# A change to a kernel

A Trainium2 kernel in raw Bass. Each change is traced through the code before it is run; then its result is given, and at the end why.

## The inputs

From the reference program:

~~~python
kernel_name = 'mk_gps_d4_gnn_r32_3acf6d'
~~~

The reference program's inputs, by name, type and shape:

~~~text
x: float32 [3125, 256]
src: int32 [50000]
dst: int32 [50000]
edge_weight: float32 [50000]
node_vec: float32 [3125]
L0_gnn_weight: float32 [256, 256]
L0_gnn_bias: float32 [256]
L0_mix_Wq: float32 [256, 256]
L0_mix_bq: float32 [256]
L0_mix_Wk: float32 [256, 256]
L0_mix_bk: float32 [256]
L0_mix_Wv: float32 [256, 256]
L0_mix_bv: float32 [256]
L0_mix_Wo: float32 [256, 256]
L0_mix_bo: float32 [256]
L0_mix_W1: float32 [256, 1024]
L0_mix_b1: float32 [1024]
L0_mix_W2: float32 [1024, 256]
L0_mix_b2: float32 [256]
L0_mix_ln1_g: float32 [256]
L0_mix_ln1_b: float32 [256]
L0_mix_ln2_g: float32 [256]
L0_mix_ln2_b: float32 [256]
L0_ffn_Wr: float32 [256, 8]
L0_ffn_br: float32 [8]
L0_ffn_W1: float32 [8, 256, 256]
L0_ffn_b1: float32 [8, 256]
L0_ffn_g1: float32 [8, 256]
L0_ffn_be1: float32 [8, 256]
L0_ffn_m1: float32 [8, 256]
L0_ffn_v1: float32 [8, 256]
L0_ffn_W2: float32 [8, 256, 256]
L0_ffn_b2: float32 [8, 256]
L0_ffn_g2: float32 [8, 256]
L0_ffn_be2: float32 [8, 256]
L0_ffn_m2: float32 [8, 256]
L0_ffn_v2: float32 [8, 256]
L0_ffn_Wo: float32 [8, 256, 256]
L0_ffn_bo: float32 [8, 256]
L1_gnn_W1: float32 [512, 256]
L1_gnn_a_src1: float32 [1, 4, 128]
L1_gnn_a_dst1: float32 [1, 4, 128]
L1_gnn_b1: float32 [512]
L1_gnn_W2: float32 [256, 512]
L1_gnn_a_src2: float32 [1, 1, 256]
L1_gnn_a_dst2: float32 [1, 1, 256]
L1_gnn_b2: float32 [256]
L1_mix_kln_weight: float32 [8, 1, 32]
L1_mix_kln_bias: float32 [8, 1, 32]
L1_mix_vln_weight: float32 [8, 1, 32]
L1_mix_vln_bias: float32 [8, 1, 32]
L1_ffn_Wr: float32 [256, 8]
L1_ffn_W1s: float32 [256, 1024]
L1_ffn_b1s: float32 [1024]
L1_ffn_W2s: float32 [1024, 256]
L1_ffn_b2s: float32 [256]
L1_ffn_W1p: float32 [8, 256, 1024]
L1_ffn_b1p: float32 [8, 1024]
L1_ffn_W2p: float32 [8, 1024, 256]
L1_ffn_b2p: float32 [8, 256]
L2_gnn_W1: float32 [256, 256]
L2_gnn_a_src1: float32 [4, 64]
L2_gnn_a_dst1: float32 [4, 64]
L2_gnn_b1: float32 [256]
L2_gnn_W2: float32 [256, 256]
L2_gnn_a_src2: float32 [1, 256]
L2_gnn_a_dst2: float32 [1, 256]
L2_gnn_b2: float32 [256]
L2_mix_t: float32 [4]
L2_mix_w_qkv: float32 [256, 384]
L2_mix_mem_kv: float32 [2, 4, 32, 4]
L2_mix_w_out: float32 [128, 256]
L2_mix_b_out: float32 [256]
L2_mix_g_out: float32 [256]
L2_mix_g_pre: float32 [256]
L2_ffn_attention_mask: float32 [8, 1, 1, 128]
L2_ffn_wr: float32 [256, 1]
L2_ffn_br: float32 [1]
L2_ffn_w1: float32 [256, 1024]
L2_ffn_b1: float32 [1024]
L2_ffn_w2: float32 [1024, 256]
L2_ffn_b2: float32 [256]
L3_gnn_gat_w: float32 [256, 256]
L3_gnn_gat_a_src: float32 [4, 64]
L3_gnn_gat_a_tgt: float32 [4, 64]
L3_gnn_gat_b: float32 [256]
L3_gnn_ln_local_g: float32 [256]
L3_gnn_ln_local_b: float32 [256]
L3_gnn_ln_global_g: float32 [256]
L3_gnn_ln_global_b: float32 [256]
L3_gnn_ln2_g: float32 [256]
L3_gnn_ln2_b: float32 [256]
L3_gnn_in_proj_w: float32 [512, 256]
L3_gnn_conv_w: float32 [256, 4]
L3_gnn_conv_b: float32 [256]
L3_gnn_x_proj_w: float32 [48, 256]
L3_gnn_dt_proj_w: float32 [256, 16]
L3_gnn_dt_proj_b: float32 [256]
L3_gnn_A_log: float32 [256, 16]
L3_gnn_D_param: float32 [256]
L3_gnn_out_proj_w: float32 [256, 256]
L3_gnn_wl: float32 [256, 256]
L3_gnn_wg: float32 [256, 256]
L3_gnn_ff1_w: float32 [512, 256]
L3_gnn_ff1_b: float32 [512]
L3_gnn_ff2_w: float32 [256, 512]
L3_gnn_ff2_b: float32 [256]
L3_mix_Wq: float32 [256, 256]
L3_mix_Wk: float32 [256, 256]
L3_mix_Wv: float32 [256, 256]
L3_mix_Wm: float32 [256, 256]
L3_mix_W1: float32 [512, 512]
L3_mix_W2: float32 [512, 256]
L3_mix_g1: float32 [256]
L3_mix_b1: float32 [256]
L3_mix_g2: float32 [256]
L3_mix_b2: float32 [256]
L3_ffn_gate_w: float32 [256, 8]
L3_ffn_gate_b: float32 [8]
L3_ffn_w1: float32 [8, 256, 1024]
L3_ffn_b1: float32 [8, 1024]
L3_ffn_w2: float32 [8, 1024, 256]
L3_ffn_b2: float32 [8, 256]
~~~

## The kernel

This version passes the check below. Parts that the changes do not touch are left out, as marked.

~~~python
from contextlib import ExitStack
import concourse.bass as bass
from concourse import mybir
from concourse.alu_op_type import AluOpType as ALU
F32 = mybir.dt.float32
BF16 = mybir.dt.bfloat16
I32 = mybir.dt.int32
ACT = mybir.ActivationFunctionType
AX = mybir.AxisListType
ts = bass.ts
N = 3125
E = 50000
D = 256
KD = D // 128
P = 125
# ... lines 16 to 18 left out
NCH = 7
NC = NCH * CW
FE = -(-E // 128)
F = -(-FE // 4) * 4
FB = 28
# ... lines 24 to 47 left out
    def sb(self, name, shape, dt=F32):
        return self.mem.enter_context(self.nc.sbuf_tensor(f"{name}_{self.n}", shape, dt))
    def sem(self, name):
        s = self.nc.alloc_semaphore(f"{name}_{self.n}")
        self.sems.append(s)
        return s
# ... lines 54 to 61 left out
    def __init__(self, eng, sem, base=0):
        self.eng, self.sem, self.base, self.n = eng, sem, base, 0
# ... lines 64 to 71 left out
def norm_cols(nc, G, src, dst, gain=None, shift=None, add=None, unbounded=False):
# ... lines 73 to 185 left out
def rms_cols(nc, G, src, dst, gain, add=None):
    with Stage(nc) as s:
# ... lines 188 to 190 left out
        sq_done, sq_sums, sum_done, root_done, steps, out_done = [
            s.sem(x) for x in ("sq", "sq_sums", "sum", "root", "steps", "out")]
        PS = G.PS
        with nc.Block() as block:
            @block.gpsimd
            def _(pool):
                for i in range(NCH):
                    if i >= 2:
                        pool.wait_ge(sum_done, i - 1)
                    pool.wait_ge(sq_done, i + 1)
                    pool.tensor_tensor(sqs[i % 2][:, :], sq[i % 2][:, 0, :], sq[i % 2][:, 1, :], ALU.add).then_inc(sq_sums, 1)
            @block.tensor
            def _(pe):
                for i in range(NCH):
                    pe.wait_ge(sq_sums, i + 1)
                    if i >= 2:
                        pe.wait_ge(root_done, i - 1)
                    pe.matmul(PS[:, i % 2, 0:CW], G.ones[:, :], sqs[i % 2][:, :], start=True, stop=True).then_inc(sum_done, 1)
# ... lines 209 to 223 left out
            def _(v):
                c = Chain(v, steps)
                for i in range(NCH):
# ... lines 227 to 230 left out
                    to = dst if add is None else tmp
# ... lines 232 to 240 left out
def dense_cols(nc, G, src, kc, w, mo, out, bias=None, func=ACT.Identity, add=None, kp=128, mp=128):
    NB = min(mo, 4)
    with Stage(nc) as s:
        W = s.sb("W", [kp, kc, mo * mp])
        B = bias if bias is not None else s.sb("B", [mp, mo])
        loaded, mm_done, out_done, zeroed = [s.sem(x) for x in ("loaded", "mm", "out", "zeroed")]
        with nc.Block() as block:
            @block.sync
            def _(sp):
                sp.dma_start(W[:, :, :], w.rearrange("(k p) m -> p k m", p=kp)).then_inc(loaded, 16)
# ... lines 251 to 271 left out
                def _(v):
                    evacuate(v, lambda i, m: v.scalar_tensor_tensor(
                        out=out[:, m, ts(i, CW)], in0=G.PS[0:mp, m % NB, 0:CW], scalar=B[:, m:m + 1],
                        in1=add[:, m, ts(i, CW)], op0=ALU.add, op1=ALU.add))
            else:
                @block.scalar
                def _(act):
                    evacuate(act, lambda i, m: act.activation(
                        out[:, m, ts(i, CW)], G.PS[0:mp, m % NB, 0:CW], func, bias=B[:, m:m + 1]))
def project_rows(nc, G, src, kc, parts, M, dst, bias=(), kp=128, mul=None, store=None):
    with Stage(nc) as s:
        W = s.sb("W", [kp, kc, M])
        B = s.sb("B", [P, M]) if bias else None
        loaded, mm_done, out_done, stored = [s.sem(x) for x in ("loaded", "mm", "out", "stored")]
        n_loads = 16 * (len(parts) + len(bias))
        with nc.Block() as block:
# ... lines 288 to 311 left out
            def _(v):
                v.sem_inc(out_done, U)
                v.wait_ge(loaded, n_loads)
                for i in range(T // U):
                    for u in range(U):
                        t = i * U + u
                        v.wait_ge(mm_done, U + t + 1)
                        to = dst[:, ts(t, 1), :].rearrange("p a m -> p (a m)")
# ... lines 320 to 326 left out
def rows_to_cols(nc, G, rows, M, dst, add=False):
    mo = M // 128
    with Stage(nc) as s:
        turned, out_done = [s.sem(x) for x in ("turned", "out")]
        with nc.Block() as block:
            @block.tensor
            def _(pe):
                pe.sem_inc(turned, U)
                for i in range(T // U):
                    for u in range(U):
                        pe.wait_ge(out_done, i * U + u + 1)
                        for m in range(mo):
                            mm = pe.transpose(G.PS[:, u, m * P:(m + 1) * P], rows[:, i * U + u, ts(m, 128)], G.ident[0:P, 0:P])
                        mm.then_inc(turned, 1)
            @block.vector
            def _(v):
# ... lines 343 to 345 left out
                for i in range(T // U):
                    for u in range(U):
                        t = i * U + u
                        v.wait_ge(turned, U + t + 1)
                        ps = G.PS[:, u, 0:mo * P].rearrange("p (m n) -> p m n", m=mo)
# ... lines 351 to 355 left out
def elu_to_cols(nc, G, rows, M, dst):
    mo = M // 128
    with Stage(nc) as s:
        low, up = [[s.sb(f"{x}{j}", [128, mo, P]) for j in range(4)] for x in ("low", "up")]
        turned, low_done, up_done, exp_done, out_done = [s.sem(x) for x in ("turned", "low", "up", "exp", "out")]
        PS = G.PS
        with nc.Block() as block:
# ... lines 363 to 372 left out
            def _(act):
                for t in range(T):
                    ps = PS[:, t % 6, 0:mo * P].rearrange("p (m n) -> p m n", m=mo)
# ... lines 376 to 398 left out
def spread_gate(nc, G, gates, n, dram):
    W = T * n
    turns = [(a, min(120, W - a)) for a in range(0, W, 120)]
    with Stage(nc) as s:
        R = s.sb("R", [128, len(turns), P])
        turned, copied, stored = [s.sem(x) for x in ("turned", "copied", "stored")]
        flat = gates.rearrange("p t e -> p (t e)")
        with nc.Block() as block:
            @block.tensor
            def _(pe):
                for j, (a, w) in enumerate(turns):
                    pe.transpose(G.PS[0:w, j, 0:P], flat[:, a:a + w], G.ident[0:P, 0:P]).then_inc(turned, 1)
            @block.vector
            def _(v):
                for j, (a, w) in enumerate(turns):
                    v.wait_ge(turned, j + 1)
                    v.tensor_copy(R[0:w, j, :], G.PS[0:w, j, 0:P]).then_inc(copied, 1)
            @block.sync
            def _(sp):
                sp.wait_ge(copied, len(turns))
                done = 0
# ... lines 420 to 439 left out
def ffn(nc, G, src, kc, w1, b1, w2, b2, F, func, out, base=None, chunks=range(NCH), weights=None, load=True, beside=Idle(), late=False):
    MH = F // 128
    with Stage(nc) as s:
# ... lines 443 to 445 left out
        Y = s.sb("Y", [128, KD, CW])
        up_done, h_done, down_done, y_done, out_done = [s.sem(x) for x in ("up", "h", "down", "y", "out")]
        with nc.Block() as block:
            @block.sync
            def _(sp):
                for k in range(kc if load else 0):
                    sp.dma_start(W1[:, k, :], w1[ts(k, 128), :]).then_inc(wt.up_here, 16)
                beside.sync(sp)
            @block.gpsimd
            def _(pool):
                beside.gpsimd(pool)
# ... lines 457 to 501 left out
            def _(v):
# ... lines 503 to 505 left out
                for i, c in enumerate(chunks):
                    if not late:
                        v.wait_ge(down_done, 4 + (i + 1) * MH)
                        for o in range(KD):
                            to = Y[:, o, :] if base is not False else out[:, o, ts(c, CW)]
# ... lines 511 to 560 left out
        stored, turned, out_done = [s.sem(x) for x in ("stored", "turned", "out")]
# ... lines 562 to 568 left out
            def _(sp):
                store(sp, 0)
                sp.wait_ge(stored, 16 * (T // U))
            @block.scalar
            def _(act):
                store(act, 1)
                act.wait_ge(stored, 16 * (T // U))
            @block.tensor
            def _(pe):
                for t in range(T):
                    if t >= 6:
                        pe.wait_ge(out_done, t - 5)
                    for m in range(KD):
                        mm = pe.transpose(G.PS[0:P, t % 6, ts(m, 128)], by_row[:, m, :, t], G.ident[:, :])
                    mm.then_inc(turned, 1)
            @block.vector
            def _(v):
                for t in range(T):
                    v.wait_ge(turned, t + 1)
                    v.tensor_copy(rows[:, t, :], G.PS[0:P, t % 6, 0:D]).then_inc(out_done, 1)
def cols_to_rows(nc, G, src, rows, kb=KD):
    with Stage(nc) as s:
        turned, out_done = [s.sem(x) for x in ("turned", "out")]
# ... lines 592 to 613 left out
        steps, ready, exp_done = [s.sem(x) for x in ("steps", "ready", "exp")]
# ... lines 615 to 626 left out
            def _(act):
                act.wait_ge(ready, 1)
                act.activation(L[:, :, :], L[:, :, :], ACT.Exp).then_inc(exp_done, 1)
def route(nc, G, L, n, top, S, put, take, gate, tile_expert):
    with Stage(nc) as s:
# ... lines 632 to 634 left out
        base, tiles, ends = s.sb("base", [P, n]), s.sb("tiles", [P, n]), s.sb("ends", [P, n])
        spare_i, kept = s.sb("spare_i", [P, T], I32), s.sb("kept", [P, T])
        NT = tile_expert.shape[1] if tile_expert is not None else n
        tile_no, tile_i, owner = s.sb("tile_no", [1, NT]), s.sb("tile_i", [1, NT], I32), s.sb("owner", [1, NT])
        steps, ready, mm_done, made = [s.sem(x) for x in ("steps", "ready", "mm", "made")]
# ... lines 640 to 642 left out
            def _(pool):
                pool.iota(spare_i[:, :], pattern=[[P, T]], base=NT * S, channel_multiplier=1).then_inc(made, 1)
                pool.iota(tile_i[:, :], pattern=[[1, NT]], base=0, channel_multiplier=0).then_inc(made, 1)
# ... lines 646 to 713 left out
            def _(pe):
                pe.wait_ge(ready, 1)
                flat = sel[:, :, :].rearrange("p t e -> p (t e)")
                pe.matmul(G.PS[0:P, 0, 0:T * n], G.upto[:, :], flat, start=True, stop=True).then_inc(mm_done, 1)
                pe.matmul(G.PS[0:P, 1, 0:T * n], G.ones[0:P, 0:P], flat, start=True, stop=True).then_inc(mm_done, 1)
class Spread(Idle):
    def __init__(self, G, s, put, top, far):
        self.G, self.put, self.top, self.far = G, put, top, far
# ... lines 722 to 724 left out
        G = self.G
# ... lines 726 to 744 left out
        self.G, self.take, self.gate, self.top, self.n_rows = G, take, gate, top, n_rows
        self.Y = [s.sb(f"expert_rows{a}", [P, T, D]) for a in range(top)]
        self.moved, self.steps = [s.sem(f"collect_moved{i}") for i in range(T // U)], s.sem("collect_steps")
# ... lines 748 to 770 left out
            def _(pe):
                r.tensor(pe)
            @block.vector
            def _(v):
                r.vector_first(v)
            @block.gpsimd
            def _(pool):
                r.gpsimd(pool)
def experts_ffn(nc, G, w1, b1, w2, b2, F, func, n, S, NT, tile_expert):
    MH, RB = F // 128, S // 128
    with Stage(nc) as s:
# ... lines 782 to 784 left out
        H, Y = s.sb("H", [128, MH, S]), [s.sb(f"Y{j}", [128, RB, D]) for j in range(2)]
# ... lines 786 to 885 left out
            def _(pool):
                r.gpsimd(pool)
            @block.vector
            def _(v):
                r.vector_first(v)
                for i in range(T // U):
                    r.add_up(v, i)
        rows_to_cols(nc, G, r.Y[0], D, G.xT, add=True)
def routed_ffn(nc, G, I, wr, br, experts, n, top, func, S, shared=None):
# ... lines 895 to 919 left out
def bn_ffn(nc, G, I, out, n_exp=8):
    names = ["W1", "W2", "Wo"]
    w = [I["L0_ffn_" + x] for x in names]
    with Stage(nc) as s:
# ... lines 924 to 930 left out
        Y = s.sb("Y", [128, KD, CW])
        steps, ready, root = [s.sem(x) for x in ("steps", "ready", "root")]
        loaded, gate_here = [[s.sem(f"{x}{j}") for j in range(2)] for x in ("loaded", "gate_here")]
        up_done, h_done, y_mm, y_done, out_done, exp_done, cur_done = [
            s.sem(x) for x in ("up", "h", "ymm", "y", "out", "expert", "cur")]
        V = lambda x: G.small("L0_ffn_" + x)
        with nc.Block() as block:
# ... lines 938 to 947 left out
            def _(pool):
                for r in range(n_exp // 2):
                    for j in range(2):
# ... lines 951 to 954 left out
                        pool.dma_start(g_sb[j][:, :], bass.AP(row.tensor, row.offset, [[0, 128], [1, NC]])).then_inc(gate_here[j], 16)
# ... lines 956 to 1030 left out
class Ranking(Idle):
    def __init__(self, G, s, key, dst):
        self.G, self.key, self.dst = G, key, dst
        self.row, self.junk = s.sb("row", [P, N]), s.sb("junk", [P, N])
        self.part, self.turned_key = s.sb("part", [P, 4, T]), s.sb("turned_key", [T, P])
        self.turned, self.copied, self.stored, self.loaded, self.cleared, self.done = [s.sem("rank_" + x) for x in (
# ... lines 1037 to 1069 left out
        G = self.G
# ... lines 1071 to 1079 left out
        turned, copied, spread, steps = [s.sem(x) for x in ("turned", "copied", "spread", "steps")]
        with nc.Block() as block:
            @block.tensor
            def _(pe):
                pe.transpose(G.PS[0:T, 0, 0:P], gate, G.ident[0:P, 0:P]).then_inc(turned, 1)
                pe.wait_ge(copied, 1)
                for t in range(T):
                    pe.matmul(G.PS[:, 1 + t // 4, ts(t % 4, P)], G.ident[0:T, t:t + 1].to_broadcast([T, 128]), row[:, :],
                              start=True, stop=True).then_inc(spread, 1)
# ... lines 1089 to 1101 left out
        steps = s.sem("steps")
        with nc.Block() as block:
            @block.vector
            def _(v):
                fn(Chain(v, steps), v)
def top_k_ffn(nc, G, I):
    kept = N // 2 - 1
    with Stage(nc) as s:
        L, R = s.sb("L", [P, T, 1]), s.sb("R", [P, T])
        flat = L[:, :, :].rearrange("p t a -> p (t a)")
        neg = s.sb("neg", [P, T])
        norm_cols(nc, G, G.xT, G.xn)
        project_rows(nc, G, G.xn, KD, [(I["L2_ffn_wr"], 0)], 1, L, [(I["L2_ffn_br"], 0)])
        vec_steps(nc, lambda c, v: c(v.tensor_scalar(neg[:, :], flat, -1.0, None, ALU.mult)))
        Y = s.sb("Y", [128, KD, NC])
        p = lambda a: I["L2_ffn_" + a]
        with Stage(nc) as s2:
            ffn(nc, G, G.xn, KD, p("w1"), G.small("L2_ffn_b1"), p("w2"), G.small("L2_ffn_b2"), 1024, ACT.Gelu_apprx_tanh, Y,
                beside=Ranking(G, s2, neg, R), late=True)
        def steps(c, v):
            c(v.tensor_scalar(R[:, :], R[:, :], float(kept), None, ALU.is_lt))
# ... lines 1123 to 1149 stand in the diff
        S = s.sb("S", [128, kb])
        zeroed, all_done, steps = [s.sem(x) for x in ("zeroed", "all", "steps")]
        with nc.Block() as block:
            @block.gpsimd
            def _(pool):
                pool.memset(Z[:, :], 0.0).then_inc(zeroed, 1)
            @block.tensor
# ... lines 1157 to 1188 left out
def attend_cols(nc, G, q, kv, ksum, out, kb=KD, add=None):
    with Stage(nc) as s:
        den = s.sb("den", [128, kb, NC]) if ksum is not None else None
        mm_done, ln_done, den_done, out_done = [s.sem(x) for x in ("mm", "ln", "den", "out")]
        first = NCH if ksum is not None else 0
        PS = G.PS
        with nc.Block() as block:
# ... lines 1196 to 1207 left out
            if ksum is not None:
                @block.scalar
                def _(act):
# ... lines 1211 to 1214 left out
                    for i in range(NCH):
                        act.wait_ge(ln_done, i + 1)
                        act.activation(den[:, :, ts(i, CW)], den[:, :, ts(i, CW)], ACT.Exp, scale=-1.0).then_inc(den_done, 1)
# ... lines 1218 to 1230 left out
flat3 = lambda a: a[:, :, :].rearrange("p a b -> p (a b)")
def copy_cols(nc, dst, src):
    vec_steps(nc, lambda c, v: c(v.tensor_copy(dst, src)))
def add_cols(nc, dst, src):
    vec_steps(nc, lambda c, v: c(v.tensor_tensor(dst, dst, src, ALU.add)))
def key_value_sums(nc, G, wk, wv, bk, bv, kv, ksum):
    V0, RS = D, 4
    with Stage(nc) as s:
        W = s.sb("W", [128, KD, 2 * D])
        B = s.sb("B", [P, 2 * D]) if bk is not None else None
        R = [s.sb(f"R{j}", [P, D + 2 * 129]) for j in range(RS)]
        low = [s.sb(f"low{j}", [P, D]) for j in range(RS)]
        S = s.sb("S", [128, KD])
        loaded, made, mm_done, moved, low_done, exp_done, key_done, summed, steps = [
            s.sem(x) for x in ("loaded", "made", "mm", "moved", "low", "exp", "key", "summed", "steps")]
# ... lines 1246 to 1248 left out
        with nc.Block() as block:
            @block.sync
            def _(sp):
                sp.dma_start(W[:, :, 0:D], wk.rearrange("(k p) m -> p k m", p=128)).then_inc(loaded, 16)
                sp.dma_start(W[:, :, D:2 * D], wv.rearrange("(k p) m -> p k m", p=128)).then_inc(loaded, 16)
                if bk is not None:
                    sp.dma_start(B[:, 0:D], over(bk, P)).then_inc(loaded, 16)
                    sp.dma_start(B[:, D:2 * D], over(bv, P)).then_inc(loaded, 16)
            @block.gpsimd
            def _(pool):
                for r in R:
                    pool.memset(r[:, V0:], 1.0).then_inc(made, 1)
# ... lines 1261 to 1280 left out
            def _(act):
                for t in range(T):
                    act.wait_ge(low_done, t + 1)
                    act.activation(low[t % RS][:, :], low[t % RS][:, :], ACT.Exp).then_inc(exp_done, 1)
            @block.vector
            def _(v):
                def evacuate(t):
                    r, ps = R[t % RS], PS[0:P, 2 + t % RS, :]
# ... lines 1289 to 1292 left out
                    if B is not None:
                        v.tensor_tensor(r[:, 0:D], ps[:, 0:D], B[:, 0:D], ALU.add).then_inc(steps, 1)
                        v.tensor_tensor(values(r), ps[:, D:2 * D].rearrange("p (b c) -> p b c", b=KD),
                                        B[:, D:2 * D].rearrange("p (b c) -> p b c", b=KD), ALU.add).then_inc(moved, 1)
                    else:
                        v.tensor_copy(r[:, 0:D], ps[:, 0:D]).then_inc(steps, 1)
                        v.tensor_copy(values(r), ps[:, D:2 * D].rearrange("p (b c) -> p b c", b=KD)).then_inc(moved, 1)
                    v.wait_ge(steps, t + 1)
                    v.tensor_scalar(low[t % RS][:, :], r[:, 0:D], 0.0, None, ALU.min).then_inc(low_done, 1)
# ... lines 1302 to 1322 left out
    dense_cols(nc, G, G.xn, KD, wq, KD, q, bias=bq)
# ... lines 1324 to 1334 left out
        norm_cols(nc, G, b, b, gain=G.vec("L0_mix_ln1_g"), shift=G.vec("L0_mix_ln1_b"))
        ffn(nc, G, b, KD, p("W1"), G.small("L0_mix_b1"), p("W2"), G.small("L0_mix_b2"), 1024, ACT.Relu, a, base=b, beside=beside)
        norm_cols(nc, G, a, G.xT, gain=G.vec("L0_mix_ln2_g"), shift=G.vec("L0_mix_ln2_b"), add=G.xT)
# ... lines 1338 to 1353 left out
                def _(sp):
                    for j, name in enumerate(("kln_weight", "kln_bias", "vln_weight", "vln_bias")):
                        sp.dma_start(wb[:, j, :], over(p(name), P)).then_inc(loaded, 16)
# ... lines 1357 to 1374 left out
                def _(act):
                    act.wait_ge(ready, 1)
                    act.activation(st[:, :], st[:, :], ACT.Sqrt, scale=1.0 / 31).then_inc(root, 1)
            outer_sums(nc, G, R, sq, kv, scale=1.0 / N)
        attend_cols(nc, G, G.xn, kv, None, o, add=G.xn)
        add_cols(nc, flat3(G.xT), flat3(o))
def mix2(nc, G, I):
    p = lambda n: I["L2_mix_" + n]
    HID = 128
    with Stage(nc) as s:
# ... lines 1385 to 1388 left out
        with Stage(nc) as s2:
            R = s2.sb("R", [P, T, 3 * HID])
# ... lines 1391 to 1403 left out
                def _(sp):
                    for j in range(2):
                        sp.dma_start(mem[:, j, :], p("mem_kv")[j].rearrange("h d n -> n (h d)")).then_inc(loaded, 16)
# ... lines 1407 to 1432 left out
                def _(pe):
                    pe.wait_ge(ready, 1)
                    pe.transpose(G.PS[:, 0, 0:P], top[:, :], G.ident[0:P, 0:P]).then_inc(turned, 1)
                    pe.wait_ge(ready, 2)
                    pe.matmul(G.PS[:, 1, 0:HID], G.ones[:, :], tr[:, :], start=True, stop=True).then_inc(turned, 1)
                @block.scalar
                def _(act):
                    act.wait_ge(ready, 3)
                    act.activation(R[:, :, 0:HID], R[:, :, 0:HID], ACT.Exp).then_inc(exp_done, 1)
                    act.activation(K, K, ACT.Exp).then_inc(exp_done, 1)
                    act.activation(mem[:, 0, :], mem[:, 0, :], ACT.Exp).then_inc(exp_done, 1)
# ... lines 1444 to 1452 left out
        attend_cols(nc, G, q, ctxm, None, q, kb=1)
# ... lines 1454 to 1465 left out
        norm_cols(nc, G, msg, msg, gain=G.vec("L3_mix_g1"), shift=G.vec("L3_mix_b1"))
        copy_cols(nc, cat[:, 0:2, :], G.xn[:, :, :])
        ffn(nc, G, cat, 4, p("W1"), G.zero, p("W2"), G.zero, 512, ACT.Relu, q, base=False)
        norm_cols(nc, G, q, G.xT, gain=G.vec("L3_mix_g2"), shift=G.vec("L3_mix_b2"), add=G.xT)
# ... lines 1470 to 1474 left out
        self.G = G
# ... lines 1476 to 1489 left out
        for i, (wt, _, W, H, a_src, a_dst) in enumerate(self.layers):
# ... lines 1491 to 1499 left out
        for i, (_, kc, W, H, _, _) in enumerate(self.layers):
# ... lines 1501 to 1507 left out
        for i, (_, kc, _, H, _, _) in enumerate(self.layers):
# ... lines 1509 to 1511 left out
        for i, (_, kc, _, H, _, _) in enumerate(self.layers):
# ... lines 1513 to 1517 left out
        self.G, self.now = G, FE - later
# ... lines 1519 to 1534 left out
def sort_edges(nc, G, I, scatter):
    MAGIC = 12582912.0
    NBATCH, NQ, GB = F // FB, F // 4, FB // 4
    with Stage(nc) as s:
# ... lines 1539 to 1549 left out
        ranks, base, place = [s.sb(x, [128, F]) for x in ("ranks", "base", "place")]
        place_i, tile_i = scatter.place, s.sb("tile_i", [128, FB], I32)
# ... lines 1552 to 1559 left out
        made, loaded, filled, turned, steps, hot, tallied, deg, summed = [s.sem(x) for x in (
            "made", "loaded", "filled", "turned", "steps", "hot", "tallied", "deg", "summed")]
# ... lines 1562 to 1681 left out
            def _(act):
                scores.load(act)
                for q in range(NQ):
                    act.wait_ge(hotT_mm, q + 1)
                    if q >= 2:
                        act.wait_ge(looked, q - 1)
                    act.activation(ohT[q % 2][:, :, :].rearrange("p f e -> p (f e)"), PS[0:P, 6 + q % 2, :], ACT.Copy).then_inc(hotT_out, 1)
# ... lines 1689 to 1818 left out
        steps, ready, turned, stored, moved = [s.sem(x) for x in ("steps", "ready", "turned", "stored", "moved")]
# ... lines 1820 to 1892 left out
            def _(sp):
                sp.dma_start(G.first_rows.rearrange("(t p) a -> p t a", p=P), G.first_at[:, :].unsqueeze(2)).then_inc(stored, 16)
                sp.wait_ge(ready, 3)
                sp.dma_start(G.slo_row.rearrange("(c t q) -> t c q", c=CT, t=TT), sloT[:, :, :]).then_inc(stored, 16)
                sp.wait_ge(ready, 4)
                sp.dma_start(G.hi_mask[:, :], mask[:, :, :].rearrange("p j b -> p (j b)")).then_inc(stored, 16)
                sp.wait_ge(stored, 48)
            @block.gpsimd
            def _(pool):
                pool.wait_ge(stored, 48)
                pool.wait_ge(ready, 5)
                for g in range(CT):
                    pool.indirect_dma_start(G.tile_first[:, g:g + 1], None, G.first_rows[:, :],
                                            bass.IndirectOffsetOnAxis(ap=first_i[:, g:g + 1], axis=0)).then_inc(moved, 16)
                pool.wait_ge(moved, 16 * CT)
def edge_weights(nc, G, AL, H, TW, loops, everywhere, sums, spare=None):
# ... lines 1909 to 1911 left out
    with Stage(nc) as s:
# ... lines 1913 to 1920 left out
        Z, B = [s.sb(x, [TT, CT, H, 128]) for x in ("Z", "B")]
# ... lines 1922 to 1926 left out
        far, apart = s.sb("far", [P, 512], BF16) if H > 1 else None, s.sem("apart")
        hot_odd = s.sem("hot_odd")
        split, hot, gathered, taken, summed, steps, dmoved, dgot, dload, zturned, tail, ready, rows_done, exp_done, back, out = [
            s.sem(x) for x in ("split", "hot", "gathered", "taken", "summed", "steps", "dmoved", "dgot", "dload", "zturned", "tail",
                               "ready", "rows", "exp", "back", "out")]
# ... lines 1932 to 2137 left out
class EdgeSums:
    def __init__(self, G, s, table, W, H, TW, acc, slots, room=None, bank=0, banks=None, split=None):
        self.G, self.table, self.W, self.H, self.TW, self.acc, self.slots = G, table, W, H, TW, acc, slots
# ... lines 2141 to 2153 left out
        self.summed, self.put, self.hot_done, self.tails, self.low, self.high = [s.sem("edge_" + x) for x in (
            "summed", "put", "hot", "tails", "low", "high")]
# ... lines 2156 to 2191 left out
        _, blocks_of = nc.values_load_multi_w_load_instructions(
            self.G.bucket[0:1, ts(b, TB)], engines=[mybir.EngineType.DVE], min_val=0, max_val=T - 1,
            skip_runtime_bounds_check_because="a count of at most T - 1 comparisons that hold")
        return blocks_of
    def add(self, v, g, b):
# ... lines 2197 to 2200 left out
        to = self.acc[:, ts(b, 1), 0:self.WH].rearrange("p a w -> p (a w)")
        if self.wide:
            to = to.rearrange("p (a w) -> p a w", a=2)
# ... lines 2204 to 2223 left out
def aggregate(nc, G, sums, early=0, own=None, ranking=None):
    NB = ET // TB
    with Stage(nc) as s:
        own_here = s.sem("own")
        with nc.Block() as block:
            @block.sync
            def _(sp):
                if ranking:
                    ranking.sync(sp)
                if own is not None:
                    sp.dma_start(own[:, :, :], sums.table.rearrange("(t p) d -> p t d", p=P)).then_inc(own_here, 16)
                    sp.wait_ge(own_here, 16)
            @block.gpsimd
            def _(pool):
                for g in range(early, ET):
                    sums.gather(pool, g)
            @block.scalar
            def _(act):
                for g in range(ET):
                    sums.scalar(act, g)
            @block.vector
            def _(v):
# ... lines 2246 to 2249 left out
                to = sums.targets(nc, 0)
                sums.scale(v, 0)
                for b in range(NB):
# ... lines 2253 to 2259 left out
                    to = to_next
# ... lines 2261 to 2265 left out
            def _(pe):
                if ranking:
                    ranking.tensor(pe)
                for g in range(ET):
                    sums.tensor(pe, g)
def table_rows(nc, G, src, kc, w, W, table, wa=None, H=0, AL=None, mul=None, acc=None, park=()):
    pair = W + 2 * H > 512
    NB = 4 if pair else 6
    with Stage(nc) as s:
        Wt = s.sb("Wt", [128, kc, W + 2 * H])
        B = [s.sb(f"B{j}", [P, U, W]) for j in range(2)]
        loaded, mm_done, out_done, scores = [s.sem(x) for x in ("loaded", "mm", "out", "scores")]
# ... lines 2278 to 2285 left out
        with nc.Block() as block:
# ... lines 2287 to 2297 left out
            def _(act):
                store(act, 1)
            if acc is not None:
                @block.gpsimd
                def _(pool):
                    pool.memset(acc[:, :, :], 0.0)
# ... lines 2304 to 2321 left out
            def _(v):
                for t in range(T):
                    b, i = t % NB, t // U
                    to = B[i % 2][:, t % U, :]
# ... lines 2326 to 2328 left out
                    if H:
                        ps = G.PS[0:P, 2 * b + 1, 0:2 * H] if pair else G.PS[0:P, b, W:W + 2 * H]
                        v.tensor_copy(AL[:, t, :], ps).then_inc(scores, 1)
                    ps = G.PS[0:P, 2 * b if pair else b, 0:W]
                    if mul is not None:
                        v.tensor_scalar(to, ps, mul[:, t:t + 1], None, ALU.mult).then_inc(out_done, 1)
                    else:
                        v.tensor_copy(to, ps).then_inc(out_done, 1)
def gat(nc, G, layer, src, kc, w, W, H, bias, acc, slots, loops=False, eps=0.0, everywhere=False, room=None, spare=None):
    C, HT = W // H, H * (1 + loops)
    table = G.table[0:N * W].rearrange("(n w) -> n w", w=W)
    with Stage(nc) as s:
        AL, TW = s.sb("AL", [P, T, 2 * H]), s.sb("TW", [128, ET, HT])
        table_rows(nc, G, src, kc, w, W, table, G.wa[layer], H, AL, acc=acc)
# ... lines 2343 to 2349 left out
        steps, ready, exp_done, loaded = [s.sem(x) for x in ("steps", "ready", "exp", "loaded")]
        with nc.Block() as block:
            @block.sync
            def _(sp):
                sp.dma_start(Bw[:, :], over(bias, P)).then_inc(loaded, 16)
            @block.scalar
            def _(act):
                if loops:
                    act.wait_ge(ready, 1)
                    act.activation(M[:, :, :], M[:, :, :], ACT.Exp).then_inc(exp_done, 1)
                    act.activation(ws[:, :, :], ws[:, :, :], ACT.Exp).then_inc(exp_done, 1)
# ... lines 2361 to 2405 left out
        steps, root = s.sem("steps"), s.sem("root")
# ... lines 2407 to 2410 left out
            def _(v):
                v.tensor_tensor(key[:, :], G.out_deg[:, :], G.noise[:, :], ALU.add).then_inc(steps, 1)
                v.tensor_scalar(dg[:, 0, :], G.out_deg[:, :], 1.0, None, ALU.max).then_inc(steps, 1)
                v.tensor_scalar(dg[:, 1, :], G.in_deg[:, :], 1.0, None, ALU.max).then_inc(steps, 1)
                v.wait_ge(root, 1)
                v.reciprocal(dg[:, :, :], dg[:, :, :]).then_inc(steps, 1)
            @block.scalar
            def _(act):
                act.wait_ge(steps, 3)
                act.activation(dg[:, :, :], dg[:, :, :], ACT.Sqrt).then_inc(root, 1)
        table_rows(nc, G, G.xn, KD, I["L0_gnn_weight"], D, table, mul=dg[:, 0, :], acc=acc)
        aggregate(nc, G, sums, ranking=ranking)
# ... lines 2423 to 2425 left out
            def _(sp):
                sp.dma_start(Bw[:, :], over(I["L0_gnn_bias"], P)).then_inc(loaded, 16)
            @block.vector
            def _(v):
                v.tensor_copy(G.place[:, :], place[:, :])
                c = Chain(v, last)
                c(v.tensor_tensor(acc[:, :, :], acc[:, :, :], dg[:, 1, :].unsqueeze(2).to_broadcast([P, T, D]), ALU.mult))
                v.wait_ge(loaded, 16)
                c(v.tensor_tensor(acc[:, :, :], acc[:, :, :], Bw[:, :].unsqueeze(1).to_broadcast([P, T, D]), ALU.add))
        rows_to_cols(nc, G, acc, D, G.xT, add=True)
def far_to_cols(nc, G, far, M, dst):
    mo = M // 128
    with Stage(nc) as s:
        X = s.sb("X", [P, T, M])
        turned, out_done = s.sem("turned"), s.sem("out")
        got = [s.sem(f"got{i}") for i in range(T // U)]
        to = dst[:, :, 0:N].rearrange("p m (q t) -> p m q t", t=T)
        def fetch(eng, half):
            for i in range(half, T // U, 2):
                eng.dma_start(X[:, i * U:(i + 1) * U, :],
                              far.rearrange("(p t) d -> p t d", t=T)[:, i * U:(i + 1) * U, :]).then_inc(got[i], 16)
        with nc.Block() as block:
            @block.sync
            def _(sp):
                fetch(sp, 0)
            @block.scalar
            def _(act):
                fetch(act, 1)
# ... lines 2454 to 2464 left out
            def _(v):
                v.memset(dst[:, :, N:NC], 0.0)
                for t in range(T):
                    v.wait_ge(turned, t + 1)
                    v.tensor_copy(to[:, :, :, t],
                                  G.PS[:, t % U, 0:mo * P].rearrange("p (m n) -> p m n", m=mo)).then_inc(out_done, 1)
def gnn1(nc, G, I):
    p = lambda n: I["L1_gnn_" + n]
    with Stage(nc) as s:
        acc = s.sb("acc", [P, T, 516])
        gat(nc, G, 0, G.xn, KD, p("W1_T"), 512, 4, p("b1"), acc, 24, eps=1e-16)
        h = s.sb("h", [128, 4, NC])
        elu_to_cols(nc, G, acc[:, :, 0:512], 512, h)
        acc2 = acc[:, :, 0:D + 1]
        gat(nc, G, 1, h, 4, p("W2_T"), D, 1, p("b2"), acc2, 48, eps=1e-16, room=flat3(h), spare=acc[:, :, 260:388])
        rows_to_cols(nc, G, acc2[:, :, 0:D], D, G.xT, add=True)
def gnn2(nc, G, I):
    p = lambda n: I["L2_gnn_" + n]
    with Stage(nc) as s:
        room = s.sb("room", [128, 24 * (D + 8)])
        h = room[:, 0:KD * NC].rearrange("p (a b) -> p a b", a=KD)
        with Stage(nc) as s2:
            acc = s2.sb("acc", [P, T, D + 8])
            gat(nc, G, 2, G.xn, KD, p("W1"), D, 4, p("b1"), acc, 24, loops=True, room=room)
            elu_to_cols(nc, G, acc[:, :, 0:D], D, h)
# ... lines 2490 to 2496 stand in the diff
        turned, out_done = s.sem("turned"), s.sem("out")
        with nc.Block() as block:
            @block.gpsimd
            def _(pool):
                for t in range(T):
                    pool.indirect_dma_start(rows[:, t, :], None, far[:, :],
                                            bass.IndirectOffsetOnAxis(ap=index[:, t:t + 1], axis=0)).then_inc(got[t // U], 16)
            @block.tensor
            def _(pe):
                for t in range(T):
                    if t % U == 0:
                        pe.wait_ge(got[t // U], 16 * U)
                    if t >= 6:
                        pe.wait_ge(out_done, t - 5)
                    for m in range(KD):
                        mm = pe.transpose(G.PS[:, t % 6, m * P:(m + 1) * P], rows[:, t, ts(m, 128)], G.ident[0:P, 0:P])
# ... lines 2513 to 2530 stand in the diff
        with nc.Block() as block:
            @block.scalar
            def _(act):
                act.activation(x, x, func).then_inc(done, 1)
def conv(nc, G, src, w, b, out):
    taps = 4
    with Stage(nc) as s:
        Wc = s.sb("Wc", [128, KD, taps])
        loaded, steps = s.sem("loaded"), s.sem("steps")
        with nc.Block() as block:
            @block.sync
            def _(sp):
                sp.dma_start(Wc[:, :, :], w.rearrange("(k p) j -> p k j", p=128)).then_inc(loaded, 16)
# ... lines 2544 to 2554 left out
def softplus_cols(nc, G, x):
    with Stage(nc) as s:
        y, l, d = [[s.sb(f"{n}{j}", [128, KD, CW]) for j in range(2)] for n in ("y", "l", "d")]
        exp_done, ln_done, steps, out_done, mags = [s.sem(n) for n in ("exp", "ln", "steps", "out", "mags")]
        with nc.Block() as block:
            @block.scalar
            def _(act):
                def fill(i):
# ... lines 2563 to 2566 left out
                    act.activation(y[i % 2][:, :, :], d[i % 2][:, :, :], ACT.Exp, scale=-1.0).then_inc(exp_done, 1)
# ... lines 2568 to 2592 left out
def step_projections(nc, G, xc, w, dt_w, dt_b, X, dt):
    R = 16
# ... lines 2595 to 2600 left out
            def _(pool):
                pool.memset(W[:, :, :], 0.0).then_inc(zeroed, 1)
                pool.memset(V[:, :], 0.0).then_inc(zeroed, 1)
            @block.sync
            def _(sp):
                sp.wait_ge(zeroed, 2)
                for j in range(3):
                    sp.dma_start(W[:, :, 32 * j:32 * j + R], w[:, j * R:(j + 1) * R].rearrange("(k p) m -> p k m", p=128)).then_inc(loaded, 16)
                sp.dma_start(V[0:R, :], dt_w).then_inc(loaded, 16)
# ... lines 2610 to 2629 left out
            def _(v):
                for i in range(NCH):
                    v.wait_ge(x_mm, i + 1)
                    v.tensor_copy(X[:, ts(i, CW)], PS[:, i % 2, 0:CW]).then_inc(x_done, 1)
            @block.scalar
            def _(act):
                for i in range(NCH):
                    for m in range(KD):
                        act.wait_ge(dt_mm, 2 * i + m + 1)
                        act.activation(dt[:, m, ts(i, CW)], PS[:, 2 + 2 * (i % 2) + m, 0:CW], ACT.Identity, bias=dt_b[:, m:m + 1]).then_inc(dt_done, 1)
def state_scan(nc, G, xc, dt, X, z, A_log, Dp, S, y, acc, make_sums):
    UN = S * KD
    with Stage(nc) as s:
# ... lines 2643 to 2647 left out
        loaded, a_done, cleared, dA_done, u_done, dB_done, h_done, last_done, hc_done, spread, summed, y_steps, out_done = [
            s.sem(x) for x in ("loaded", "a", "cleared", "dA", "u", "dB", "h", "last", "hc", "spread", "summed",
                               "y", "out")]
        PS = G.PS
        sums, acc_clear, NB = make_sums(s), s.sem("acc_clear"), ET // TB
        with nc.Block() as block:
            @block.gpsimd
            def _(pool):
                pool.memset(acc[:, :, :], 0.0).then_inc(acc_clear, 1)
                for g in range(ET):
                    sums.gather(pool, g)
            @block.sync
            def _(sp):
                sp.dma_start(A[:, :, :], A_log.rearrange("(k p) s -> p k s", p=128)).then_inc(loaded, 16)
            @block.scalar
            def _(act):
                act.wait_ge(loaded, 16)
                act.activation(A[:, :, :], A[:, :, :], ACT.Exp).then_inc(a_done, 1)
# ... lines 2666 to 2669 left out
                for m in range(NCH * S):
                    i, t = divmod(m, S)
                    for k in range(KD):
# ... lines 2673 to 2677 left out
                        act.activation(dA[n % 4][:, :], dt[:, k, ts(i, CW)], ACT.Exp, scale=A[:, k, t:t + 1]).then_inc(dA_done, 1)
# ... lines 2679 to 2707 left out
            def _(v):
# ... lines 2709 to 2741 left out
                to = sums.targets(nc, 0)
                sums.scale(v, 0)
                for m in range(NCH * S):
# ... lines 2745 to 2771 left out
                    to = to_next
# ... lines 2773 to 2777 left out
        steps, loaded = s.sem("steps"), s.sem("loaded")
        with nc.Block() as block:
            @block.sync
            def _(sp):
                sp.dma_start(Bw[:, :], over(bias, P)).then_inc(loaded, 16)
# ... lines 2783 to 2792 left out
def gnn3(nc, G, I):
    p = lambda n: I["L3_gnn_" + n]
    S, R = 16, 16
    far = G.far[0:N * D].rearrange("(n w) -> n w", w=D)
# ... lines 2797 to 2801 left out
    with Stage(nc) as s:
        place_i = G.place
# ... lines 2804 to 2809 left out
        with Stage(nc) as s2:
# ... lines 2811 to 2826 left out
            state_scan(nc, G, xc, dt, X, z, p("A_log"), G.vec("L3_gnn_D_param"), S, xc, acc, beside)
# ... lines 2828 to 2830 left out
            with nc.Block() as block:
                @block.sync
                def _(sp):
                    sp.dma_start(G.kept[2], flat3(local)).then_inc(restored, 16)
                    sp.dma_start(flat3(G.xn), G.kept[1]).then_inc(restored, 16)
                    sp.dma_start(flat3(G.xT), G.kept[0]).then_inc(restored, 16)
            dense_cols(nc, G, xc, KD, p("out_proj_w_T"), KD, z)
            finish(nc, G, z, far)
            with Stage(nc) as s3:
                s3.sem("all_back")
                with nc.Block() as block:
# ... lines 2842 to 2859 stand in the diff
        act_cols(nc, g[:, :, :], ACT.Sigmoid)
        def blend(c, v):
            c(v.tensor_tensor(flat3(hl), flat3(hl), flat3(ha), ALU.subtract))
            c(v.tensor_tensor(flat3(hl), flat3(hl), flat3(g), ALU.mult))
            c(v.tensor_tensor(flat3(hl), flat3(hl), flat3(ha), ALU.add))
        vec_steps(nc, blend)
        ffn(nc, G, hl, KD, p("ff1_w_T"), G.small("L3_gnn_ff1_b"), p("ff2_w_T"), G.small("L3_gnn_ff2_b"), 512, ACT.Relu, g, base=hl)
        norm_cols(nc, G, g, G.xT, gain=G.vec("L3_gnn_ln2_g"), shift=G.vec("L3_gnn_ln2_b"), add=G.xT)
GNN = {2: gnn1, 4: gnn2, 6: gnn3}
MIX = {2: mix1, 4: mix2, 6: mix3}
def build(nc, I, out):
    class G:
        pass
    with ExitStack() as mem:
        mem.enter_context(nc.allow_non_contiguous_dma(reason="biases, a feature to a partition"))
        sb = lambda name, shape, dt=F32: mem.enter_context(nc.sbuf_tensor(name, shape, dt))
        G.xx = sb("xx", [128, 2 * KD, NC])
        G.xT, G.xn = G.xx[:, 0:KD, :], G.xx[:, KD:2 * KD, :]
        G.ident, G.ones, G.mean = sb("ident", [128, 128]), sb("ones", [128, 128]), sb("mean", [128, 128])
        G.blockmask, G.before, G.upto = sb("blockmask", [128, 128]), sb("before", [P, P]), sb("upto", [P, P])
# ... lines 2880 to 2885 left out
        dram = lambda name, shape, dt=F32: nc.dram_tensor(name, shape, dt, kind="Internal").ap()
# ... lines 2887 to 2893 left out
        G.vectors, G.vec = vectors, lambda name: vectors[:, VECTORS.index(name), :]
# ... lines 2895 to 2898 left out
        G.table = dram("table", (N * 512,))
        G.wa = [dram(f"wa{i}", (kc * 128, 2 * h)) for i, (kc, h) in enumerate(((2, 4), (4, 1), (2, 4), (2, 1), (2, 4)))]
        G.slo_row, G.hi_mask = dram("slo_row", (ET * 128,), BF16), dram("hi_mask", (128, ET * T), BF16)
        G.dst_row = dram("dst_row", (-(-E // 512) * 512,))
        G.first_rows = dram("first_rows", (N, 1), I32)
        G.fills = {h: dram(f"fill{h}", ((ET + T) * 128, h)) for h in (1, 4)}
        G.first_at, G.tile_first = sb("first_at", [P, T], I32), sb("tile_first", [TT, CT], I32)
        G.keep, G.edge_of = sb("keep", [TT, CT, 128], BF16), sb("edge_of", [TT, CT, 129], BF16)
        G.in_first, G.in_last = sb("in_first", [TT, CT, 128], BF16), sb("in_last", [TT, CT, 128], BF16)
# ... lines 2908 to 2914 stand in the diff
            if k == 0:
                with Stage(nc) as s:
                    scatter = Scatter(G, s, 126)
                    sort_edges(nc, G, I, scatter)
                    norm_cols(nc, G, G.xT, G.xn)
                    mix0(nc, G, I, scatter)
                edge_views(nc, G)
                gnn0(nc, G, I)
            elif k in MIX:
                norm_cols(nc, G, G.xT, G.xn)
                GNN[k](nc, G, I)
                MIX[k](nc, G, I)
            if k == 1:
                with Stage(nc) as s:
                    L = s.sb("L", [P, T, 8])
                    norm_cols(nc, G, G.xT, G.xn)
# ... lines 2931 to 2960 left out
~~~

## The check

Each version is built for the chip and then run in the instruction-level simulator with its race detector on. The run must end, and the outputs must be finite and agree with the reference within bounds. A version can fail by a data race, a semaphore race, a deadlock, NaN or inf, wrong values, a read of memory that it has not written, or a refusal by the build. The simulator fills memory that was never written with NaN and refuses most reads of bytes that still belong to an earlier tile.

## Change 1, to the kernel above

~~~diff
--- before.py
+++ after.py
@@ -1123,27 +1123,39 @@
             c(v.tensor_tensor(flat, flat, R[:, :], ALU.mult))
         vec_steps(nc, steps)
         gated_add(nc, G, flat, Y, G.xT)
-def elu_like(nc, x, n, plus_one):
-    p = x.shape[0]
+def elu_like(nc, x, n, plus_one, add=None):
+    p, pieces = x.shape[0], 7
+    w = n // pieces
     with Stage(nc) as s:
         m = s.sb("m", [p, n])
-        low, e = s.sem("low"), s.sem("exp")
-        steps = s.sem("steps")
-        with nc.Block() as block:
-            @block.vector
-            def _(v):
-                v.tensor_scalar(m[:, :], x, 0.0, None, ALU.min).then_inc(low, 1)
-                v.wait_ge(e, 1)
-                if plus_one:
-                    v.scalar_tensor_tensor(out=x, in0=x, scalar=0.0, in1=m[:, :], op0=ALU.max, op1=ALU.add).then_inc(steps, 1)
-                else:
-                    v.tensor_scalar(m[:, :], m[:, :], -1.0, None, ALU.add).then_inc(steps, 1)
-                    v.wait_ge(steps, 1)
-                    v.scalar_tensor_tensor(out=x, in0=x, scalar=0.0, in1=m[:, :], op0=ALU.max, op1=ALU.add).then_inc(steps, 1)
+        low, e, added = s.sem("low"), s.sem("exp"), s.sem("added")
+        with nc.Block() as block:
+            @block.vector
+            def _(v):
+                def lower(i):
+                    if add is not None:
+                        v.tensor_tensor(x[:, ts(i, w)], x[:, ts(i, w)], add[:, ts(i, w)], ALU.add).then_inc(added, 1)
+                        v.wait_ge(added, i + 1)
+                    v.tensor_scalar(m[:, ts(i, w)], x[:, ts(i, w)], 0.0, None, ALU.min).then_inc(low, 1)
+                def join(i):
+                    v.wait_ge(e, i + 1)
+                    if plus_one:
+                        v.scalar_tensor_tensor(out=x[:, ts(i, w)], in0=x[:, ts(i, w)], scalar=0.0, in1=m[:, ts(i, w)],
+                                               op0=ALU.max, op1=ALU.add)
+                    else:
+                        v.scalar_tensor_tensor(out=x[:, ts(i, w)], in0=m[:, ts(i, w)], scalar=-1.0, in1=x[:, ts(i, w)],
+                                               op0=ALU.add, op1=ALU.max)
+                lower(0)
+                lower(1)
+                for i in range(pieces):
+                    if i + 2 < pieces:
+                        lower(i + 2)
+                    join(i)
             @block.scalar
             def _(act):
-                act.wait_ge(low, 1)
-                act.activation(m[:, :], m[:, :], ACT.Exp).then_inc(e, 1)
+                for i in range(pieces):
+                    act.wait_ge(low, i + 1)
+                    act.activation(m[:, ts(i, w)], m[:, ts(i, w)], ACT.Exp).then_inc(e, 1)
 def outer_sums(nc, G, Kr, Vr, dst, ksum=None, kb=KD, extra=None, scale=1.0):
     with Stage(nc) as s:
         Z = s.sb("Z", [P, 128])
@@ -2490,7 +2502,7 @@
         acc = s.sb("acc2", [P, T, D + 2])
         gat(nc, G, 3, h, KD, p("W2"), D, 1, p("b2"), acc, 40, loops=True)
         rows_to_cols(nc, G, acc[:, :, 0:D], D, G.xT, add=True)
-def gather_to_cols(nc, G, far, index, dst):
+def gather_to_cols(nc, G, far, index, base, dst):
     with Stage(nc) as s:
         rows = s.sb("rows", [P, T, D])
         got = [s.sem(f"got{i}") for i in range(T // U)]
@@ -2513,18 +2525,11 @@
                     mm.then_inc(turned, 1)
             @block.vector
             def _(v):
+                v.tensor_copy(dst[:, :, N:NC], base[:, :, N:NC])
                 for t in range(T):
                     v.wait_ge(turned, t + 1)
                     ps = G.PS[:, t % 6, 0:KD * P].rearrange("p (m n) -> p m n", m=KD)
-                    v.tensor_tensor(dst[:, :, ts(t, P)], dst[:, :, ts(t, P)], ps, ALU.add).then_inc(out_done, 1)
-def dma(nc, to, of):
-    with Stage(nc) as s:
-        done = s.sem("done")
-        with nc.Block() as block:
-            @block.sync
-            def _(sp):
-                sp.dma_start(to, of).then_inc(done, 16)
-                sp.wait_ge(done, 16)
+                    v.tensor_tensor(dst[:, :, ts(t, P)], base[:, :, ts(t, P)], ps, ALU.add).then_inc(out_done, 1)
 def act_cols(nc, x, func):
     with Stage(nc) as s:
         done = s.sem("done")
@@ -2842,18 +2847,21 @@
                     @block.sync
                     def _(sp):
                         sp.wait_ge(restored, 48)
+        hl, ha, g = [s.sb(x, [128, KD, NC]) for x in ("hl", "ha", "g")]
+        local_back = s.sem("local_back")
+        with nc.Block() as block:
+            @block.sync
+            def _(sp):
+                sp.dma_start(flat3(hl), G.kept[2]).then_inc(local_back, 16)
+        gather_to_cols(nc, G, far, place_i, G.xn, ha)
+        norm_cols(nc, G, ha, ha, gain=G.vec("L3_gnn_ln_global_g"), shift=G.vec("L3_gnn_ln_global_b"), unbounded=True)
         with Stage(nc) as s2:
-            ha = s2.sb("ha", [128, KD, NC])
-            copy_cols(nc, flat3(ha), flat3(G.xn))
-            gather_to_cols(nc, G, far, place_i, ha)
-            norm_cols(nc, G, ha, ha, gain=G.vec("L3_gnn_ln_global_g"), shift=G.vec("L3_gnn_ln_global_b"), unbounded=True)
-            dma(nc, G.aside, flat3(ha))
-        hl = s.sb("hl", [128, KD, NC])
-        dma(nc, flat3(hl), G.kept[2])
-        ha, g = s.sb("ha", [128, KD, NC]), s.sb("g", [128, KD, NC])
-        dma(nc, flat3(ha), G.aside)
-        add_cols(nc, flat3(hl), flat3(G.xn))
-        elu_like(nc, flat3(hl), KD * NC, False)
+            s2.sem("all_back")
+            with nc.Block() as block:
+                @block.sync
+                def _(sp):
+                    sp.wait_ge(local_back, 16)
+        elu_like(nc, flat3(hl), KD * NC, False, add=flat3(G.xn))
         norm_cols(nc, G, hl, hl, gain=G.vec("L3_gnn_ln_local_g"), shift=G.vec("L3_gnn_ln_local_b"))
         dense_cols(nc, G, hl, KD, p("wl_T"), KD, g)
         dense_cols(nc, G, ha, KD, p("wg_T"), KD, g, add=g)
@@ -2908,7 +2916,7 @@
         G.ends_run, G.pad = sb("ends_run", [TT, CT, 128], BF16), sb("pad", [TT, CT, 128], BF16)
         G.cont, G.gates = sb("cont", [4, ET + 1], BF16), sb("gates", [4, 2, ET], BF16)
         G.slots, G.results = dram("slots", (24 * 384 + N, D)), dram("results", (24 * 384, D))
-        G.aside, G.kept, G.far = dram("aside", (128, KD * NC)), dram("kept", (3, 128, KD * NC)), dram("far", (N * D,))
+        G.kept, G.far = dram("kept", (3, 128, KD * NC)), dram("far", (N * D,))
         setup(nc, G, I["x"])
         p = lambda name: I[name]
         for k in range(BLOCKS):
~~~

### Trace

1. Hunks in order.
- `elu_like` gains `add`. It works in 7 pieces of width `w = n // pieces`. Semaphores are `low`, `e`, `added`; `steps` is gone. Buffers are `m`, `x` and `add`.
- `gather_to_cols` gains `base`. A pad copy is added, the add reads `base` instead of `dst`, and helper `dma` is removed.
- In `gnn3`, `hl`, `ha`, `g` are allocated together in `s`. `hl` is loaded under `local_back` beside the gather and the global norm; the wait comes in a later block. The trip through `G.aside` is gone, and `add_cols` moves into `elu_like`.
- `build` drops the DRAM tensor `aside`.

2. Do seven pieces cover `x`? For the printed caller `n = KD * NC = 2 * 7 * CW = 14*CW`, so `w = 2*CW` exactly and `ts(6, w)` ends at 14*CW. No tail is lost, because `NC = NCH * CW` with `NCH = 7`. Another caller, with `plus_one` true, would lie in left-out lines. Its `n` is not printed, so nothing can be said about divisibility there; an array of shape [P, T, D] would give 6400, which 7 does not divide, while a column array is exact. No printed line makes such a call.

3. Counts in `elu_like` with `add`. Vector issues `lower(0)`: the add raises `added` to 1, then `wait_ge(added, 1)`, then the min raises `low` to 1. `lower(1)` brings both to 2. At i = 0 comes `lower(2)` (3, 3), then `join(0)` waits `e >= 1`. Scalar has waited `low >= 1` and raises `e` to 1. At i = 3: `lower(5)` gives 6, and `join(3)` waits `e >= 4`, which needs `low >= 4`, already sent. At i = 4: `lower(6)` gives 7. At i = 5 and 6 nothing is lowered; the waits are `e >= 6` and `e >= 7`, and Scalar reaches 7 with `low` = 7. Vector never needs an `e` whose `low` stands behind it in its own queue, so there is no cycle. Each semaphore has one incrementing engine, so no count can be met by someone else's increment.

4. Is a same-engine read left stale? The Trainium skill, on the Vector engine, says the DRAIN does not make a same-engine read after write safe. The min reads `x` piece i, just written by the add, and `v.wait_ge(added, i + 1)` stands between. `join(i)` reads `x` piece i after that same wait, and reads `m` piece i after `e >= i + 1`. Scalar reads `m` after `low >= i + 1`. `join(i)` overwrites `x` piece i, last read by the min, whose completion leads through `low` to `e`. Neighbouring instructions `lower(i + 2)` and `join(i)` touch different pieces. In the form without `add`, `x` comes from an earlier block, and the same chains hold.

5. The joins carry no increment. Does the next block see their writes? The old last instruction incremented `steps`, but nothing waited on it afterwards, so the order already came from the close of the block and stage. `v.memset(dst[:, :, N:NC], 0.0)` in `far_to_cols` likewise carries no increment of its own. The code of `Stage` is left out. The removed `steps` wait belonged to the separate subtract, which is gone too.

6. Is the new arithmetic ELU? Output is max(m - 1, x) with m = exp(min(x, 0)). For x = 2: m = 1, max(0, 2) = 2. For x = -1: 0.368 - 1 = -0.632, above -1, so -0.632. For x = 0 the result is 0. As exp(x) - 1 >= x, the max picks the right branch; table error near zero only shifts tiny values. The operands are fp32 in SBUF starting at partition 0, with an immediate scalar; `out` equals `in1` element for element. Legal and right.

7. `gather_to_cols(nc, G, far, place_i, G.xn, ha)`. Who writes `ha`? Tiles t = 0..24 write columns 0..124, up to 3000..3124. `v.tensor_copy(dst[:, :, N:NC], base[:, :, N:NC])` writes the rest, so no element of `ha` stays unwritten before `norm_cols`. The copy and the tile writes are disjoint. `tensor_tensor` has one PSUM input (250 fp32 of one bank) and one SBUF input, within the limit of one PSUM tensor input. Banks `t % 6` and the waits `out_done >= t - 5` are untouched, and the Vector increments still number 25.

8. Is `G.xn` whole at that point? It is refilled from `G.kept[1]` under `restored`, and `sp.wait_ge(restored, 48)` with its stage closes before the new allocations. The pad columns come with `flat3(G.xn)`. The old `copy_cols` read the same bytes at the same place.

9. The early load of `hl`. Source `G.kept[2]` is stored from `local` under `restored`, and 48 = 3 × 16 covers that store in full. The load is issued on the same sync engine after that wait, so the DRAM read follows landed data. Destination: `hl` may lie over buffers of the closed `s2`. `local` was read by that same store, also covered by 48, and the other users ended with their stages. Could the load hit live memory? `rows` and the scratch of the norm are allocated while `hl` is held by `s`, so they lie elsewhere.

10. Who first reads `hl`? `elu_like` does, in `lower(0)`. Between stand `sp.wait_ge(local_back, 16)` and the close of stage `s2`, which holds `s2.sem("all_back")`, the form already used for `restored`. Only one DMA increments `local_back`, so 16 means everything landed. It belongs to `s`, so nested stages, which clear their own lists, do not touch it.

11. Space. The gather now stands beside three column arrays plus `rows` of 25*256*4 = 25600 bytes. The old ELU stood beside the same three plus `m` of 14*CW*4 bytes, about 25000. Growth is a few hundred bytes, and the earlier `s2` with `xc`, `dt`, `X`, `z` and the scratch of `state_scan` was wider. No tight total is indicated.

12. Removed names. `dma` and `G.aside` have no remaining use in printed lines; left-out lines could hold one, which cannot be checked. `hl` is finished before `wl_T` is applied, `g` is first written by `dense_cols`, and `ha` keeps its normalized values until `wg_T`.

13. Weighing. No fault is met in the printed path. The riskiest new access is the `hl` load in flight through the gather and the global norm, closed by `sp.wait_ge(local_back, 16)` and the stage around it. Remaining doubt lies in unseen callers of `elu_like` and unseen uses of `dma`. The forecast is that the version passes.

Verdict before the run: it passes the check (chance of passing: 88 in 100).

### Result

The version passed the check. It also gave the right result on a Trainium2 chip.

## Why change 1 passed

A near version read memory that it had not written, or went out of bounds:

~~~text
RuntimeError: Attempt to read data for sbuf tensor ha_90 (id: 598) accessed memory that's potentially conflicting with
  - z_93 (line 49, 
~~~

From that version to this one:

~~~diff
--- before.py
+++ after.py
@@ -2526,4 +2526,5 @@
             @block.vector
             def _(v):
+                v.tensor_copy(dst[:, :, N:NC], base[:, :, N:NC])
                 for t in range(T):
                     v.wait_ge(turned, t + 1)
~~~

The riskiest point is the pad of `ha`. The removed `copy_cols(nc, flat3(ha), flat3(G.xn))` filled every column. The new gather writes `dst[:, :, ts(t, P)]` for t = 0 to 24, which is columns 0 to 3124, while `ha` is NC wide. Columns N to NC are written only by `v.tensor_copy(dst[:, :, N:NC], base[:, :, N:NC])`.

The near version differs by that single line. Its message says that a read of `ha_90` met memory potentially conflicting with `z_93`, so bytes of `ha` still belonged to an earlier buffer. The read is likely in `norm_cols(nc, G, ha, ha, ...)`, the next printed use of `ha`; the message does not name the reader. The rule comes from the check: the simulator refuses most reads of bytes that still belong to an earlier tile. The code supplies the missing write.

The other new overlap, the load of `hl` during the gather, is closed by `sp.wait_ge(local_back, 16)` before `elu_like`. One DMA increments that semaphore, and the DMA page of the Trainium skill says only the full 16 means that all data landed. What the near version would give on a chip is not run.

The trace in hindsight. The forecast was right. Step 7 decided it: it asked who writes `ha` past column 3124 and named the added copy, which is the line the near version lacks. Step 13 ranked the `hl` load as riskiest; step 10 closes that one soundly as well.



Step 2 left other callers of `elu_like` open, step 5 the code of `Stage`, and step 12 unseen uses of `dma`; the pass settles these for this build. In step 11 "about 25000" and "was wider" rest on left-out lines, since CW and the earlier stage's shapes are not printed; the build shows that the space suffices.

To carry over. When a full-buffer copy is replaced by a loop that takes its base operand from another buffer, multiply out the loop's range and check that every remaining column of the destination, pad included, is written before a full-width read.
